# A change to a kernel

A Trainium2 kernel in raw Bass. Each change is traced through the code before it is run; then its result is given, and at the end why.

## The inputs

The reference program's inputs, by name, type and shape:

~~~text
x: float32 [8, 256, 512]
ctx_2048: float32 [8, 256, 512]
L0_xattn_Wq: float32 [512, 512]
L0_xattn_Wk: float32 [128, 512]
L0_xattn_Wv: float32 [128, 512]
L0_xattn_Wfc: float32 [512, 512]
L0_xattn_bfc: float32 [512]
L0_ffn_gate_w: float32 [32, 512]
L0_ffn_Wg: float32 [32, 512, 192]
L0_ffn_Wu: float32 [32, 512, 192]
L0_ffn_Wd: float32 [32, 192, 512]
L0_ffn_cWg: float32 [16, 512, 128]
L0_ffn_cWu: float32 [16, 512, 128]
L0_ffn_cWd: float32 [16, 128, 512]
~~~

## The kernel

This version passes the check below. Parts that the changes do not touch are left out, as marked.

~~~python
from contextlib import ExitStack
import concourse.bass as bass
from concourse import mybir
ALU = mybir.AluOpType
# ... lines 5 to 14 stand in the diff
NB, S = 8, 256
TT = S // P
# ... lines 17 to 28 stand in the diff
        ps = lambda n, s: ctx.enter_context(nc.psum_tensor(n, s, F32))
        sem = lambda n: ctx.enter_context(nc.semaphore(n))
# ... lines 31 to 76 stand in the diff
                unit(1, i * 2)
            unit(6, 0)
            unit(7, 0)
        block = ctx.enter_context(nc.Block())
# ... lines 81 to 129 stand in the diff
            stack_qk(1, 1)
            def unit(u, off):
                b = off + u
                if u < 6:
                    load_ctx(b + 2, u % 2)
                if u < 7:
                    stack_max(b + 1, (u + 1) % 2)
                if u < 6:
                    stack_qk(b + 2, u % 2)
            units(sp, unit)
# ... lines 140 to 205 stand in the diff
                    dve.wait_ge(xt_full, tile + 1)
# ... lines 207 to 398 stand in the diff
TILE = P
NS = (NT * P * K_) // TILE + E_
IL, IS = 192, 128
IW = IL + IS
SMALL = 0.05
NW = 2
def route(nc, gate_w, xs, ident, xd, tabs):
    w4, dest, tok, slot_e, slot_buf, cum_i = tabs
    with ExitStack() as ctx:
        sb = lambda n, s, d: ctx.enter_context(nc.sbuf_tensor(n, s, d))
        ps = lambda n, s: ctx.enter_context(nc.psum_tensor(n, s, F32))
        sem = lambda n: ctx.enter_context(nc.semaphore(n))
        gw = sb("gw", [P, C, E_], F32)
        st6, mv = sb("r_st6", [P, NT, 6], F32), sb("r_mv", [P, NT, 2], F32)
        eps, std, rstd = sb("r_eps", [P, 1], F32), sb("r_std", [P, NT], F32), sb("r_rstd", [P, NT], F32)
        xn = [sb(f"r_xn{i}", [P, D], F32) for i in range(2)]
        xnT = [sb(f"r_xnT{i}", [P, C, P], F32) for i in range(2)]
# ... lines 416 to 425 left out
        row = sb("row", [P, 1], F32)
# ... lines 427 to 435 left out
        sl, cum, base, zero = (sb(n, [P, E_], F32) for n in ("sl", "cum", "base", "zero"))
# ... lines 437 to 449 left out
        gw_loaded, iotas, tri = sem("gw_loaded"), sem("iotas"), sem("tri")
        step = sem("r_step")
        var_ready, std_ready = sem("r_var"), sem("r_std_ready")
        xn_ready, xn_stored = sem("r_xn"), [sem(f"r_stored{i}") for i in range(2)]
        xt_full, xt_empty, lg_full, lg_empty = sem("r_xtf"), sem("r_xte"), sem("r_lgf"), sem("r_lge")
        d4_ready, e4_ready = sem("d4_ready"), sem("e4_ready")
        mask_ready, pos_full, tabs_in, tab_used, tab_full = (sem(n) for n in (
# ... lines 457 to 459 left out
        def _(sp):
            sp.dma_start(gw[:, :, :], gate_w).then_inc(gw_loaded, DMA)
            with sp.Fori(0, NT // 2) as i:
                for p in range(2):
                    t = i * 2 + p
                    sp.wait_ge(xn_ready, t + 1)
                    sp.dma_start(xd[bass.ds(t * P, P), :], xn[p][:, :]).then_inc(xn_stored[p], DMA)
# ... lines 467 to 469 left out
        def _(pool):
            pool.sem_inc(xn_stored[0], DMA)
            pool.sem_inc(xn_stored[1], DMA)
# ... lines 473 to 483 left out
            pool.affine_select(out=upper[:, :], in_=upper[:, :], compare_op=ALU.is_gt, fill=0.0, base=0,
                               pattern=[[1, P]], channel_multiplier=-1).then_inc(tri, 1)
        @block.scalar
        def _(act):
            act.wait_ge(var_ready, 1)
            act.activation(std[:, :], mv[:, :, 1], ACT.Sqrt, bias=eps[:, :]).then_inc(std_ready, 1)
            with act.Fori(0, NT // 2) as i:
                for p in range(2):
                    t = i * 2 + p
                    act.wait_ge(xt_full, t + 3)
                    act.copy(xnT[p][:, :, :], xt_ps[p][:, :].rearrange("p (c t) -> p c t", c=C)).then_inc(xt_empty, 1)
            act.wait_ge(d4_ready, 1)
            act.activation(e4[:, :, :], d4[:, :, :], ACT.Exp).then_inc(e4_ready, 1)
        @block.tensor
        def _(pe):
            pe.sem_inc(xt_full, 2)
            pe.wait_ge(gw_loaded, DMA)
            with pe.Fori(0, NT // 2) as i:
                for p in range(2):
                    t = i * 2 + p
                    pe.wait_ge(xn_ready, t + 1)
# ... lines 505 to 507 left out
                    pe.wait_ge(xt_empty, t + 1)
# ... lines 509 to 529 left out
        def _(dve):
# ... lines 531 to 535 left out
            dve.sem_inc(lg_empty, 2)
            dve.sem_inc(tab_used, K_)
# ... lines 538 to 543 left out
            s.then_inc(var_ready, 1)
            dve.wait_ge(std_ready, 1)
            done(dve.reciprocal(rstd[:, :], std[:, :]))
            def normalise(t, p):
                dve.wait_ge(xt_full, t + 1)
                dve.wait_ge(xn_stored[p], (t - p) * (DMA // 2) + DMA)
                dve.tensor_scalar(xn[p][:, :], xs[:, bass.ds(t, 1), :].rearrange("p a d -> p (a d)"),
                                  mv[:, bass.ds(t, 1), 0], rstd[:, bass.ds(t, 1)], ALU.subtract,
                                  ALU.mult).then_inc(xn_ready, 1)
# ... lines 553 to 571 left out
            dve.tensor_tensor(d4[:, :, :], top[:, :, 0:K_], top[:, :, 0:1].broadcast_to([P, NT, K_]),
                              ALU.subtract).then_inc(d4_ready, 1)
# ... lines 574 to 581 left out
            dve.tensor_tensor(mask[:, :, :], m1[:, :, :], m2[:, :, :], ALU.add).then_inc(mask_ready, 1)
# ... lines 583 to 615 left out
            with dve.Fori(0, NT) as t:
                for k in range(K_):
# ... lines 618 to 621 left out
                    dve.tensor_scalar(ohq[k][:, 1, :], iota_q[:, :], q1, tcol[:, bass.ds(t, 1)], ALU.is_equal,
                                      ALU.mult).then_inc(tabs_in, 1)
# ... lines 624 to 627 left out
def experts(nc, wgu_l, wgu_s, wd_l, wd_s, xs, ident, xd, yd, tabs, out):
    w4, dest, tok, slot_e, slot_buf, cum_i = tabs
    with ExitStack() as ctx:
        sb = lambda n, s, d: ctx.enter_context(nc.sbuf_tensor(n, s, d))
        ps = lambda n, s: ctx.enter_context(nc.psum_tensor(n, s, F32))
        sem = lambda n: ctx.enter_context(nc.semaphore(n))
        GU = sb("GU", [P, NW, C, 2, IW], F32)
# ... lines 635 to 648 left out
        w_loaded = [sem(f"w_loaded{i}") for i in range(NW)]
        experts_ready, slots_done = sem("experts_ready"), sem("slots_done")
        idx_ready, x_loaded = sem("idx_ready"), [sem(f"xg_loaded{i}") for i in range(2)]
        xt_full, xt_empty, gu_full = sem("xt_full2"), sem("xt_empty2"), sem("gu_full")
        sg_ready, a_ready, at_full, at_empty = sem("sg_ready"), sem("a_ready"), sem("at_full"), sem("at_empty")
        y_empty, y_stored = sem("y_empty"), [sem(f"y_stored{i}") for i in range(2)]
        yi_ready, yg_loaded = sem("yi_ready"), [sem(f"yg_loaded{i}") for i in range(2)]
        passed = sem("e_passed")
        yg_used, added, out_stored = sem("yg_used"), sem("added"), sem("out_stored")
        block = ctx.enter_context(nc.Block())
        @block.sync
        def _(sp):
            def load(i, p):
# ... lines 662 to 664 left out
                dst = GU[:, p].rearrange("p c g f -> p (c g) f")
                sp.dma_start(dst[:, :, 0:IL], gl).then_inc(w_loaded[p], DMA)
                sp.dma_start(dst[:, :, IL:IW], gs).then_inc(w_loaded[p], DMA)
                dl = wd_l[bass.ds(e, 1)].rearrange("e r d -> (e r) d")
                ds = wd_s[bass.ds(i, 1)].rearrange("e r d -> (e r) d")
                sp.dma_start(DW[:, p, 0, :], dl[0:P, :]).then_inc(w_loaded[p], DMA)
                sp.dma_start(DW[0:IL - P, p, 1, :], dl[P:IL, :]).then_inc(w_loaded[p], DMA)
                sp.dma_start(DW[:, p, 2, :], ds).then_inc(w_loaded[p], DMA)
            def arrived(i, p):
                sp.wait_ge(w_loaded[p], i * 5 * DMA + 5 * DMA)
                sp.sem_inc(experts_ready, 1)
# ... lines 676 to 685 left out
            with sp.Fori(0, NT) as t:
                sp.wait_ge(added, t * K_ + K_)
                sp.dma_start(out[bass.ds(t * P, P), :],
                             xs[:, bass.ds(t, 1), :].rearrange("p a d -> p (a d)")).then_inc(out_stored, DMA)
            sp.wait_ge(out_stored, NT * DMA)
        @block.gpsimd
        def _(pool):
            with pool.Fori(0, NS // 2) as i:
                for p in range(2):
                    s = i * 2 + p
                    pool.wait_ge(xt_full, s + 1)
                    pool.tensor_copy(idx[p][:, :], tok[:, bass.ds(s, 1)]).then_inc(idx_ready, 1)
                    pool.wait_ge(idx_ready, s + 1)
                    pool.sem_inc(passed, 1)
                    pool.indirect_dma_start(xg[p][:, :], None, xd[:, :], bass.IndirectOffsetOnAxis(idx[p][:, :], 0))\
                        .then_inc(x_loaded[p], DMA)
            for p in range(2):
                pool.wait_ge(y_stored[p], DMA * (NS // 2 + 1))
            with pool.Fori(0, NT // 2) as i:
                for p in range(2):
# ... lines 706 to 710 left out
                    pool.sem_inc(passed, 1)
# ... lines 712 to 722 left out
        def _(act):
            act.sem_inc(y_stored[0], DMA)
            act.sem_inc(y_stored[1], DMA)
            def x_evac(s, p):
                act.wait_ge(xt_full, s + 3)
                act.copy(xT[p][:, :, :], xt_ps[p][:, :].rearrange("p (c t) -> p c t", c=C)).then_inc(xt_empty, 1)
# ... lines 729 to 731 left out
            def y_evac(s, p):
                act.wait_ge(slots_done, s + 1)
                act.wait_ge(y_stored[p], (s - p) * (DMA // 2) + DMA)
                act.copy(yb[p][:, :], y_ps[:, :]).then_inc(y_empty, 1)
                act.wait_ge(y_empty, s + 1)
                act.dma_start(yd[bass.ds(s * TILE, TILE), :], yb[p][:, :]).then_inc(y_stored[p], DMA)
# ... lines 738 to 753 left out
        def _(dve):
# ... lines 755 to 758 left out
            def gated(s, p):
                dve.wait_ge(sg_ready, s + 1)
                dve.tensor_tensor(a[p][:, 0:IL], u_ps[p][:, 0:IL], sg[p][:, 0:IL], ALU.mult)
                dve.scalar_tensor_tensor(a[p][:, IL:IW], u_ps[p][:, IL:IW], SMALL, sg[p][:, IL:IW], ALU.mult,
                                         ALU.mult).then_inc(a_ready, 1)
# ... lines 764 to 771 left out
            dve.sem_inc(yg_used, 2)
            with dve.Fori(0, NT // 2) as i:
                for p in range(2):
                    t = i * 2 + p
                    dve.wait_ge(yg_loaded[p], i * K_ * DMA + K_ * DMA)
                    xt = xs[:, bass.ds(t, 1), :].rearrange("p a d -> p (a d)")
# ... lines 778 to 782 left out
                    dve.sem_inc(yg_used, 1)
        @block.tensor
        def _(pe):
            pe.sem_inc(xt_full, 2)
            def transpose_x(s, p):
                if p is not None:
                    pe.wait_ge(x_loaded[p], (s - p) * (DMA // 2) + DMA)
                for c in range(C):
                    m = pe.transpose(xt_ps[p][:, c * P:(c + 1) * P], xg[p][:, c * P:(c + 1) * P], ident[:, :])
                m.then_inc(xt_full, 1)
            def gate_up(s, p, buf):
                pe.wait_ge(xt_empty, s + 1)
                for ps_, g in ((g_ps, 0), (u_ps, 1)):
                    for c in range(C):
                        m = pe.matmul(ps_[p][:, 0:IW], xT[p][:, c, :],
                                      GU[:, bass.ds(buf, 1), c, g, :].rearrange("p a f -> p (a f)"),
                                      start=(c == 0), stop=(c == C - 1))
                m.then_inc(gu_full, 1)
            def transpose_a(s, p):
                pe.wait_ge(a_ready, s + 1)
                pe.transpose(at_ps[:, 0, :], a[p][:, 0:P], ident[:, :])
                pe.transpose(at_ps[0:IL - P, 1, :], a[p][:, P:IL], ident[:, :])
                pe.transpose(at_ps[:, 2, :], a[p][:, IL:IW], ident[:, :]).then_inc(at_full, 1)
            def down(s, p, buf):
                pe.wait_ge(at_empty, s + 1)
                if not (isinstance(s, int) and s == 0):
                    pe.wait_ge(y_empty, s)
                for c in range(3):
                    rows = slice(0, IL - P) if c == 1 else slice(0, P)
                    m = pe.matmul(y_ps[:, :], aT[p][rows, c, :],
                                  DW[rows, bass.ds(buf, 1), c, :].rearrange("p a d -> p (a d)"),
                                  start=(c == 0), stop=(c == 2))
                m.then_inc(slots_done, 1)
            def slot(s, p, first=False, last=False):
                e = pe.value_load(slot_e[0:1, bass.ds(s, 1)], min_val=0, max_val=E_ - 1)
                buf = pe.value_load(slot_buf[0:1, bass.ds(s, 1)], min_val=0, max_val=NW - 1)
# ... lines 819 to 823 left out
                gate_up(s, p, buf)
                if not first:
                    down(s - 1, 1 - p, pe.value_load(slot_buf[0:1, bass.ds(s - 1, 1)], min_val=0, max_val=NW - 1))
            transpose_x(0, 0)
            slot(0, 0, first=True)
            slot(1, 1)
            with pe.Fori(1, NS // 2 - 1) as i:
                slot(i * 2, 0)
                slot(i * 2 + 1, 1)
            slot(NS - 2, 0)
            slot(NS - 1, 1, last=True)
# ... lines 835 to 843 stand in the diff
        sb = lambda n, s, d: ctx.enter_context(nc.sbuf_tensor(n, s, d))
        xs, ident = sb("xs", [P, NT, D], F32), sb("ident", [P, P], F32)
        tabs = (sb("w4", [P, NT, K_], F32), sb("dest", [P, NT, K_], U32), sb("tok", [P, NS], U32),
                sb("slot_e", [P, NS], I32), sb("slot_buf", [P, NS], I32), sb("cum_i", [P, E_], I32))
        attention(nc, t["x"], t["ctx"], t["wq"], t["wk"], t["wv"], t["wfc"], t["bfc"], xs, ident, qd, kd, md)
        route(nc, t["gate_w"], xs, ident, xd, tabs)
        experts(nc, t["wgu_l"], t["wgu_s"], t["wd_l"], t["wd_s"], xs, ident, xd, yd, tabs, out)
def kernel(**inputs):
    import numpy as np
# ... lines 853 to 859 stand in the diff
        n, _, f = g.shape
        return np.stack([g, u], 1).reshape(n, 2, C, P, f).transpose(0, 3, 2, 1, 4).reshape(n, P, 2 * C, f)
    arrays = {
        "x": a["x"].reshape(NT * P, D),
        "ctx": a["ctx_2048"].transpose(0, 2, 1).reshape(NB, C, P, S).transpose(0, 2, 1, 3),
        "wq": rows_in(a["L0_xattn_Wq"].T[:, order]),
        "wk": rows_in(a["L0_xattn_Wk"].T),
        "wv": rows_in(a["L0_xattn_Wv"].T),
        "wfc": rows_in(a["L0_xattn_Wfc"].T),
        "bfc": np.broadcast_to(a["L0_xattn_bfc"], (P, D)),
        "gate_w": rows_in(a["L0_ffn_gate_w"].T),
# ... lines 871 to 875 left out
    arrays = {f"in_{k}": np.ascontiguousarray(v) for k, v in arrays.items()}
    nc = bacc.Bacc("TRN2", target_bir_lowering=False, num_devices=1)
    t = {k[3:]: nc.dram_tensor(k, v.shape, F32, kind="ExternalInput").ap() for k, v in arrays.items()}
    out = nc.dram_tensor("out_x", (NT * P, D), F32, kind="ExternalOutput").ap()
    build(nc, t, out)
    r = run_bass_kernel_spmd(nc, [arrays], core_ids=[0])
    return r.results[0]["out_x"].reshape(NB, S, D)
~~~

## The check

Each version is built for the chip and then run in the instruction-level simulator with its race detector on. The run must end, and the outputs must be finite and agree with the reference within bounds. A version can fail by a data race, a semaphore race, a deadlock, NaN or inf, wrong values, a read of memory that it has not written, or a refusal by the build. The simulator fills memory that was never written with NaN and refuses most reads of bytes that still belong to an earlier tile.

## Change 1, to the kernel above

~~~diff
--- before.py
+++ after.py
@@ -5,10 +5,10 @@
 ACT = mybir.ActivationFunctionType
 AX = mybir.AxisListType
 F32 = mybir.dt.float32
-F32R = mybir.dt.float32r
 I32 = mybir.dt.int32
 U32 = mybir.dt.uint32
 BF16 = mybir.dt.bfloat16
+F16 = mybir.dt.float16
 P = 128
 D = 512
 C = D // P
@@ -17,12 +17,19 @@
 NT = NB * TT
 H, G, DH = 32, 8, 16
 J = H // 2
-VW = DH + 1
 EPS = 1e-5
 DMA = 16
-ROWS_QK = 3 * DH
-ROWS_ST = ROWS_QK + 2
-BANK = dict(AV0=0, AV1=1, AV2=0, AV3=1, MT=0, XT0=1, XT1=0, QP0=1, QP1=0, KV=1, OT0=0, FC0=1, OT1=0, FC1=1)
+Q_PART = (0, 0, 0, 1, 1, 2)
+K_PART = (0, 1, 2, 0, 1, 0)
+ROWS_QK = DH * len(Q_PART)
+ROWS_ST = ROWS_QK + 3
+NP = 4
+LAG = 3
+QLAG = 4
+GAIN = 15
+def due(j):
+    upto = lambda n: max(0, n * J // (J - QLAG))
+    return range(upto(j - QLAG), upto(j + 1 - QLAG))
 def attention(nc, x_in, ctx_in, wq, wk, wv, wfc, bfc, xs, ident, qd, kd, md):
     with ExitStack() as ctx:
         sb = lambda n, s, d: ctx.enter_context(nc.sbuf_tensor(n, s, d))
@@ -31,46 +38,59 @@
         Wq, Wfc = sb("Wq", [P, C, D], F32), sb("Wfc", [P, C, D], F32)
         Wk, Wv = sb("Wk", [P, C, P], F32), sb("Wv", [P, C, P], F32)
         Bfc = sb("Bfc", [P, D], F32)
+        identb = sb("identb", [P, P], BF16)
         ctxT = [sb(f"ctxT{i}", [P, C, S], F32) for i in range(2)]
         st6 = sb("st6", [P, NT, 6], F32)
         mv = sb("mv", [P, NT, 2], F32)
-        eps = sb("eps", [P, 1], F32)
-        std, rstd, nmean = sb("std", [P, NT], F32), sb("rstd", [P, NT], F32), sb("nmean", [P, NT], F32)
+        eps, gain = sb("eps", [P, 1], F32), sb("gain", [P, 1], F32)
+        std, rstd = sb("std", [P, NT], F32), sb("rstd", [P, NT], F32)
         xn = sb("xn", [P, TT, D], F32)
         xnT = sb("xnT", [P, C, S], F32)
-        qhl = sb("qhl", [P, 2, C * S], F32R)
-        khl = sb("khl", [P, 2, S], F32R)
-        qst = [sb(f"qst{i}", [P, J, S], F32R) for i in range(2)]
-        kst = [sb(f"kst{i}", [P, G, S], F32R) for i in range(2)]
-        va = [sb(f"va{i}", [P, TT, G, VW], F32) for i in range(2)]
-        mx = sb("mx", [P, TT, 2, J], F32)
-        nmh = sb("nmh", [P, TT, H], F32R)
-        nm = sb("nm", [P, TT, 2, H], F32)
-        mts = sb("mts", [P, P], F32R)
+        q3 = sb("q3", [P, 3, C * S], BF16)
+        kv = [sb(f"kv{i}", [P, 4, 2 * S], BF16) for i in range(2)]
+        res = [sb(f"res{i}", [P, 2 * S], F32) for i in range(3)]
+        qst = [sb(f"qst{i}", [P, H, S], BF16) for i in range(2)]
+        kst = [sb(f"kst{i}", [P, G, S], BF16) for i in range(2)]
+        mx = sb("mx", [P, TT, H], F32)
+        mres = sb("mres", [P, TT, H], F32)
+        nm = sb("nm", [P, TT, 3, H], BF16)
+        mts = sb("mts", [3 * H, S], BF16)
         pt = [sb(f"pt{i}", [P, 2, TT, S], F32) for i in range(2)]
-        rec = [sb(f"rec{i}", [P, TT, 8, 1], F32) for i in range(2)]
+        ph = [sb(f"ph{i}", [P, 2, TT, S], F16) for i in range(NP)]
+        pl = [sb(f"pl{i}", [P, 2, TT, S], F16) for i in range(NP)]
+        rec = [sb(f"rec{i}", [P, TT * C, 1], F32) for i in range(2)]
+        av = [sb(f"av{i}", [P, TT * C, DH], F32) for i in range(2)]
         o = sb("o", [P, TT, D], F32)
         oT = [sb(f"oT{i}", [P, C, P], F32) for i in range(2)]
         s1 = [ps(f"s1{i}", [P, TT, S]) for i in range(2)]
         stp = [ps(f"stp{i}", [P, 2, TT, S]) for i in range(2)]
         work = [ps(f"work{i}", [P, 512]) for i in range(2)]
-        x_loaded, w_loaded, passed = sem("x_loaded"), sem("w_loaded"), sem("passed")
+        flat = lambda bank: bank[:, :, :].rearrange("p t s -> p (t s)")
+        mt_bank = flat(s1[0]).bitcast(BF16)[0:3 * H, 0:S]
+        XT, QP, KV = (flat(s1[1]), flat(s1[0])), (flat(s1[1]), flat(s1[0])), flat(s1[1])
+        OT, FC = work[0], work[1]
+        w_loaded, passed = sem("w_loaded"), sem("passed")
+        x_loaded = [sem(f"x_loaded{n}") for n in range(4)]
         c_loaded = [sem(f"c_loaded{i}") for i in range(2)]
         ident_ready, set_up = sem("ident_ready"), sem("set_up")
         stats, var_ready, std_ready, rstd_ready = sem("stats"), sem("var_ready"), sem("std_ready"), sem("rstd_ready")
         xn_ready, xb_ready = sem("xn_ready"), sem("xb_ready")
         xt_full, qp_full, kv_full, mt_full = sem("xt_full"), sem("qp_full"), sem("kv_full"), sem("mt_full")
         ot_full, fc_full = sem("ot_full"), sem("fc_full")
-        xt_empty, qp_empty, kv_empty, mt_empty = sem("xt_empty"), sem("qp_empty"), sem("kv_empty"), sem("mt_empty")
+        xt_empty, pr_empty, mt_empty = sem("xt_empty"), sem("pr_empty"), sem("mt_empty")
         av_empty, ot_empty, fc_empty = sem("av_empty"), sem("ot_empty"), sem("fc_empty")
-        hi_ready, kl_ready = sem("hi_ready"), sem("kl_ready")
+        hi_ready, mid_ready, lo_ready = sem("hi_ready"), sem("mid_ready"), sem("lo_ready")
         qk_stored, stack_ready = sem("qk_stored"), sem("stack_ready")
         s1_ready, max_done = sem("s1_ready"), sem("max_done")
-        nmh_done, nm_done = sem("nmh_done"), sem("nm_done")
+        nm_step, nm_done = sem("nm_step"), sem("nm_done")
         m_stored, m_ready = sem("m_stored"), sem("m_ready")
-        st_ready, exp_done, av_done = sem("st_ready"), sem("exp_done"), sem("av_done")
-        rec_done = sem("rec_done")
-        bank = lambda name: work[BANK[name]]
+        st_ready, ph_done, exp_done, pl_done, av_done = (
+            sem("st_ready"), sem("ph_done"), sem("exp_done"), sem("pl_done"), sem("av_done"))
+        rec_done, sum_done = sem("rec_done"), sem("sum_done")
+        def parts(par, n):
+            if n == 2:
+                return [kv[par][:, l, :] for l in range(3)]
+            return [q3[:, l, n * 512:(n + 1) * 512] for l in range(3)]
         def units(eng, unit):
             with eng.Fori(0, 3) as i:
                 unit(0, i * 2)
@@ -81,49 +101,40 @@
         @block.sync
         def _(sp):
             xv = x_in.rearrange("(n t p) d -> n p t d", n=4, p=P)
-            for n in range(4):
-                sp.dma_start(xs[:, 4 * n:4 * n + 4, :], xv[n]).then_inc(x_loaded, DMA)
+            sp.dma_start(xs[:, 0:4, :], xv[0]).then_inc(x_loaded[0], DMA)
             sp.dma_start(Wq[:, :, :], wq).then_inc(w_loaded, DMA)
-            sp.dma_start(Wk[:, :, :], wk).then_inc(w_loaded, DMA)
-            sp.dma_start(Wv[:, :, :], wv).then_inc(w_loaded, DMA)
-            sp.dma_start(Wfc[:, :, :], wfc).then_inc(w_loaded, DMA)
-            sp.dma_start(Bfc[:, :], bfc).then_inc(w_loaded, DMA)
             def load_ctx(b, par):
                 src = ctx_in[bass.ds(b, 1)].rearrange("b p c t -> (b p) c t")
                 sp.dma_start(ctxT[par][:, :, :], src).then_inc(c_loaded[par], DMA)
+            sp.dma_start(Wk[:, :, :], wk).then_inc(w_loaded, DMA)
+            sp.dma_start(Wv[:, :, :], wv).then_inc(w_loaded, DMA)
+            load_ctx(0, 0)
+            for n in range(1, 4):
+                sp.dma_start(xs[:, 4 * n:4 * n + 4, :], xv[n]).then_inc(x_loaded[n], DMA)
+            load_ctx(1, 1)
+            sp.dma_start(Wfc[:, :, :], wfc).then_inc(w_loaded, DMA)
+            sp.dma_start(Bfc[:, :], bfc).then_inc(w_loaded, DMA)
             def stack_qk(b, par):
-                sp.wait_ge(qp_empty, b * 2 + 2)
-                sp.sem_inc(passed, 1)
-                sp.wait_ge(kl_ready, b + 1)
+                sp.wait_ge(lo_ready, b * 3 + 6)
                 sp.sem_inc(passed, 1)
                 q_b = qd[bass.ds(b, 1)].rearrange("b p l n -> (b p) l n")
                 k_b = kd[bass.ds(b, 1)].rearrange("b p l n -> (b p) l n")
-                sp.dma_start(q_b, qhl[:, :, :].bitcast(F32)).then_inc(qk_stored, DMA)
-                sp.dma_start(k_b, khl[:, :, :].bitcast(F32)).then_inc(qk_stored, DMA)
+                sp.dma_start(q_b, q3[:, :, :]).then_inc(qk_stored, DMA)
+                sp.dma_start(k_b, kv[par][:, 0:3, 0:S]).then_inc(qk_stored, DMA)
                 sp.wait_ge(qk_stored, b * 2 * DMA + 2 * DMA)
-                q_v = qd[bass.ds(b, 1)].rearrange("b (r h d) l n -> (b r) d l h n", r=2, d=DH)
-                k_v = kd[bass.ds(b, 1)].rearrange("b (g d) l n -> (b d) l g n", d=DH)
-                for r in range(2):
-                    for row, l in enumerate((0, 0, 1)):
-                        at = 64 * r + DH * row
-                        dst = qst[par][at:at + DH, :, :].bitcast(F32).rearrange("d (h c) t -> d h (c t)", c=C)
-                        sp.dma_start(dst, q_v[r, :, l]).then_inc(stack_ready, DMA)
-                    for row, l in enumerate((0, 1, 0)):
-                        at = 64 * r + DH * row
-                        sp.dma_start(kst[par][at:at + DH, :, :].bitcast(F32), k_v[:, l]).then_inc(stack_ready, DMA)
+                q_v = qd[bass.ds(b, 1)].rearrange("b (g d) l n -> (b l) d g n", d=DH)
+                k_v = kd[bass.ds(b, 1)].rearrange("b (g d) l n -> (b l) d g n", d=DH)
+                for row, (ql, kl) in enumerate(zip(Q_PART, K_PART)):
+                    rows = slice(DH * row, DH * row + DH)
+                    dst = qst[par][rows, :, :].rearrange("d (g c) t -> d g (c t)", c=C)
+                    sp.dma_start(dst, q_v[ql]).then_inc(stack_ready, DMA)
+                    sp.dma_start(kst[par][rows, :, :], k_v[kl]).then_inc(stack_ready, DMA)
             def stack_max(b, par):
                 sp.wait_ge(mt_empty, b + 1)
-                m_b = md[bass.ds(b, 1)].rearrange("b l r j (t q) -> b t (l r j) q", t=TT)
-                m_b = m_b.rearrange("b t n q -> (b t) n q")
-                for t in range(TT):
-                    sp.dma_start(m_b[t], mts[t * 2 * H:(t + 1) * 2 * H, :].bitcast(F32)).then_inc(m_stored, DMA)
-                sp.wait_ge(m_stored, b * 2 * DMA + 2 * DMA)
-                m_v = md[bass.ds(b, 1)].rearrange("b l r j t -> (b r) l j t")
-                for r in range(2):
-                    at = 64 * r + ROWS_QK
-                    sp.dma_start(qst[par][at:at + 2, :, :].bitcast(F32), m_v[r]).then_inc(m_ready, DMA)
-            load_ctx(0, 0)
-            load_ctx(1, 1)
+                sp.dma_start(md[bass.ds(b, 1)].rearrange("b l h s -> (b l h) s"), mts[:, :]).then_inc(m_stored, DMA)
+                sp.wait_ge(m_stored, b * DMA + DMA)
+                sp.dma_start(qst[par][ROWS_QK:ROWS_ST, :, :], md[bass.ds(b, 1)].rearrange("b l h s -> (b l) h s"))\
+                  .then_inc(m_ready, DMA)
             sp.wait_ge(set_up, 1)
             stack_qk(0, 0)
             stack_max(0, 0)
@@ -140,66 +151,102 @@
         @block.gpsimd
         def _(pool):
             pool.memset(ident[:, :], 0.0).then_inc(ident_ready, 1)
-            pool.wait_ge(ident_ready, 1)
-            pool.affine_select(out=ident[:, :], in_=ident[:, :], compare_op=ALU.not_equal, fill=1.0, base=0,
-                               pattern=[[-1, P]], channel_multiplier=1).then_inc(ident_ready, 1)
+            pool.memset(identb[:, :], 0.0).then_inc(ident_ready, 1)
+            pool.wait_ge(ident_ready, 2)
+            for eye in (ident, identb):
+                pool.affine_select(out=eye[:, :], in_=eye[:, :], compare_op=ALU.not_equal, fill=1.0, base=0,
+                                   pattern=[[-1, P]], channel_multiplier=1).then_inc(ident_ready, 1)
             for i in range(2):
-                pool.memset(kst[i][:, :, :].bitcast(F32), 1.0)
-                m = pool.memset(va[i][:, :, :, :], 1.0)
+                pool.memset(kst[i][:, :, :], 1.0)
+                m = pool.memset(kv[i][:, 3, :], 1.0)
             m.then_inc(set_up, 1)
             pool.wait_ge(w_loaded, 5 * DMA)
-            with pool.Fori(0, NT) as tile:
-                pool.wait_ge(xn_ready, tile + 1)
-                xt = xs[:, bass.ds(tile, 1), :].rearrange("p a d -> p (a d)")
-                pool.tensor_tensor(xt, xt, Bfc[:, :], ALU.add).then_inc(xb_ready, 1)
+            pool.sem_inc(pl_done, 2)
+            pool.sem_inc(lo_ready, 3)
+            def add_bias(b):
+                for t in range(TT):
+                    tile = b * TT + t
+                    pool.wait_ge(xn_ready, tile + 1)
+                    xt = xs[:, bass.ds(tile, 1), :].rearrange("p a d -> p (a d)")
+                    pool.tensor_tensor(xt, xt, Bfc[:, :], ALU.add).then_inc(xb_ready, 1)
+            def low_part(b, par, n):
+                pool.wait_ge(mid_ready, b * 3 + n + 1)
+                two, three = parts(par, n)[1:]
+                pool.tensor_tensor(three, res[n][:, :], two, ALU.subtract).then_inc(lo_ready, 1)
+            for b in range(2):
+                for n in range(3):
+                    low_part(b, b, n)
+                add_bias(b)
+            def unit(u, off):
+                b = off + u
+                for j in range(J):
+                    pool.wait_ge(exp_done, b * J + j + 3)
+                    pool.tensor_tensor(pl[j % NP][:, :, :, :], pt[j % 2][:, :, :, :], ph[j % NP][:, :, :, :],
+                                       ALU.subtract).then_inc(pl_done, 1)
+                if u < 6:
+                    add_bias(b + 2)
+                    for n in range(3):
+                        low_part(b + 2, u % 2, n)
+            units(pool, unit)
         @block.scalar
         def _(act):
-            act.wait_ge(var_ready, 1)
-            act.activation(std[:, :], mv[:, :, 1], ACT.Sqrt, bias=eps[:, :]).then_inc(std_ready, 1)
-            act.sem_inc(ot_empty, 2)
+            for k in range(4):
+                act.wait_ge(var_ready, k + 1)
+                act.activation(std[:, 4 * k:4 * k + 4], mv[:, 4 * k:4 * k + 4, 1], ACT.Sqrt,
+                               bias=eps[:, :]).then_inc(std_ready, 1)
+            act.sem_inc(ot_empty, 1)
             act.sem_inc(exp_done, 2)
-            def project_evac(b):
+            def project_evac(b, par):
                 for t in range(TT):
                     act.wait_ge(xt_full, b * TT + t + 3)
-                    src = bank(f"XT{t}")[:, :].rearrange("p (c t) -> p c t", c=C)
+                    src = XT[t].rearrange("p (c t) -> p c t", c=C)
                     act.copy(xnT[:, :, t * P:(t + 1) * P], src).then_inc(xt_empty, 1)
+                if not (isinstance(b, int) and b == 0):
+                    act.wait_ge(qk_stored, b * 2 * DMA)
                 for n in range(2):
                     act.wait_ge(qp_full, b * 2 + n + 1)
-                    act.copy(qhl[:, 0, n * 512:(n + 1) * 512], bank(f"QP{n}")[:, :]).then_inc(hi_ready, 1)
+                    act.copy(parts(par, n)[0], QP[n]).then_inc(hi_ready, 1)
+                    act.wait_ge(pr_empty, b * 3 + n + 1)
+                    act.copy(parts(par, n)[1], res[n][:, :]).then_inc(mid_ready, 1)
                 act.wait_ge(kv_full, b + 1)
-                act.copy(khl[:, 0, :], bank("KV")[:, 0:S]).then_inc(hi_ready, 1)
-            project_evac(0)
-            project_evac(1)
+                act.copy(parts(par, 2)[0], KV).then_inc(hi_ready, 1)
+                act.wait_ge(pr_empty, b * 3 + 3)
+                act.copy(parts(par, 2)[1], res[2][:, :]).then_inc(mid_ready, 1)
+            project_evac(0, 0)
+            project_evac(1, 1)
             def unit(u, off):
                 b = off + u
                 for j in range(J):
                     act.wait_ge(st_ready, b * J + j + 1)
                     act.wait_ge(av_done, b * J + j + 1)
-                    act.activation(pt[j % 2][:, :, :, :], stp[j % 2][:, :, :, :], ACT.Exp,
+                    act.activation(ph[j % NP][:, :, :, :], stp[j % 2][:, :, :, :], ACT.Exp, bias=gain[:, :],
+                                   scale=DH ** -0.5).then_inc(ph_done, 1)
+                    act.wait_ge(pl_done, b * J + j + 1)
+                    act.activation(pt[j % 2][:, :, :, :], stp[j % 2][:, :, :, :], ACT.Exp, bias=gain[:, :],
                                    scale=DH ** -0.5).then_inc(exp_done, 1)
                 if u < 6:
-                    project_evac(b + 2)
+                    project_evac(b + 2, u % 2)
                 for t in range(TT):
                     act.wait_ge(ot_full, b * TT + t + 1)
-                    act.copy(oT[t][:, :, :], bank(f"OT{t}")[:, :].rearrange("p (c t) -> p c t", c=C))\
-                       .then_inc(ot_empty, 1)
+                    act.copy(oT[t][:, :, :], OT[:, :].rearrange("p (c t) -> p c t", c=C)).then_inc(ot_empty, 1)
             units(act, unit)
         @block.vector
         def _(dve):
             dve.sem_inc(max_done, 2)
-            dve.sem_inc(fc_empty, 2)
+            dve.sem_inc(fc_empty, 1)
             dve.memset(eps[:, :], EPS)
-            for t in range(NT):
-                dve.wait_ge(x_loaded, DMA * 4)
-                dve.bn_stats(st6[:, t, :], xs[:, t, :]).then_inc(stats, 1)
-            for t in range(NT):
-                dve.wait_ge(stats, t + 1)
-                m = dve.bn_aggr(mv[:, t, :], st6[:, t, :])
-            m.then_inc(var_ready, 1)
-            dve.wait_ge(std_ready, 1)
-            dve.reciprocal(rstd[:, :], std[:, :]).then_inc(rstd_ready, 1)
-            dve.wait_ge(rstd_ready, 1)
-            dve.wait_ge(var_ready, 1)
+            dve.memset(gain[:, :], GAIN * 0.6931471805599453)
+            def statistics(k):
+                dve.wait_ge(x_loaded[k], DMA)
+                for t in range(4 * k, 4 * k + 4):
+                    dve.bn_stats(st6[:, t, :], xs[:, t, :]).then_inc(stats, 1)
+                for t in range(4 * k, 4 * k + 4):
+                    dve.wait_ge(stats, t + 1)
+                    m = dve.bn_aggr(mv[:, t, :], st6[:, t, :])
+                m.then_inc(var_ready, 1)
+                dve.wait_ge(std_ready, k + 1)
+                dve.reciprocal(rstd[:, 4 * k:4 * k + 4], std[:, 4 * k:4 * k + 4]).then_inc(rstd_ready, 1)
+                dve.wait_ge(rstd_ready, k + 1)
             def normalise(b):
                 for t in range(TT):
                     tile = b * TT + t
@@ -207,192 +254,200 @@
                     dve.tensor_scalar(xn[:, t, :], xs[:, bass.ds(tile, 1), :].rearrange("p a d -> p (a d)"),
                                       mv[:, bass.ds(tile, 1), 0], rstd[:, bass.ds(tile, 1)],
                                       ALU.subtract, ALU.mult).then_inc(xn_ready, 1)
-            def low_parts(b, par):
-                for n in range(2):
-                    dve.wait_ge(hi_ready, b * 3 + n + 1)
-                    half = slice(n * 512, (n + 1) * 512)
-                    dve.tensor_tensor(qhl[:, 1, half], bank(f"QP{n}")[:, :], qhl[:, 0, half].bitcast(F32),
-                                      ALU.subtract).then_inc(qp_empty, 1)
-                dve.wait_ge(hi_ready, b * 3 + 3)
-                dve.tensor_tensor(khl[:, 1, :], bank("KV")[:, 0:S], khl[:, 0, :].bitcast(F32),
-                                  ALU.subtract).then_inc(kl_ready, 1)
-                dve.wait_ge(set_up, 1)
-                dve.tensor_copy(va[par][:, :, :, 0:DH],
-                                bank("KV")[:, S:2 * S].rearrange("p (t g d) -> p t g d", t=TT, g=G))\
-                   .then_inc(kv_empty, 1)
+            def residue(b, par, n):
+                dve.wait_ge(hi_ready, b * 3 + n + 1)
+                dve.wait_ge(lo_ready, b * 3 + n + 1)
+                dve.tensor_tensor(res[n][:, :], KV if n == 2 else QP[n], parts(par, n)[0],
+                                  ALU.subtract).then_inc(pr_empty, 1)
             def row_max(b, j):
                 for r in range(2):
                     dve.wait_ge(s1_ready, b * H + 2 * j + r + 1)
-                    dve.tensor_reduce(mx[:, :, r, j:j + 1], s1[r][:, :, :], AX.X, ALU.max).then_inc(max_done, 1)
+                    dve.tensor_reduce(mx[:, :, 2 * j + r:2 * j + r + 1], s1[r][:, :, :], AX.X, ALU.max)\
+                       .then_inc(max_done, 1)
             def split_max(b):
                 dve.wait_ge(max_done, b * H + H + 2)
-                m_v = mx[:, :, :, :].rearrange("p t r j -> p t (r j)")
-                dve.tensor_scalar(nmh[:, :, :], m_v, -1.0, None, ALU.mult).then_inc(nmh_done, 1)
-                dve.wait_ge(nmh_done, b + 1)
-                dve.tensor_copy(nm[:, :, 0, :], nmh[:, :, :].bitcast(F32))
-                dve.scalar_tensor_tensor(nm[:, :, 1, :], m_v, -1.0, nmh[:, :, :].bitcast(F32), ALU.mult,
-                                         ALU.subtract).then_inc(nm_done, 1)
+                dve.tensor_scalar(nm[:, :, 0, :], mx[:, :, :], -1.0, None, ALU.mult).then_inc(nm_step, 1)
+                dve.wait_ge(nm_step, b * 3 + 1)
+                dve.scalar_tensor_tensor(mres[:, :, :], mx[:, :, :], -1.0, nm[:, :, 0, :], ALU.mult,
+                                         ALU.subtract).then_inc(nm_step, 1)
+                dve.wait_ge(nm_step, b * 3 + 2)
+                dve.tensor_copy(nm[:, :, 1, :], mres[:, :, :]).then_inc(nm_step, 1)
+                dve.wait_ge(nm_step, b * 3 + 3)
+                dve.tensor_tensor(nm[:, :, 2, :], mres[:, :, :], nm[:, :, 1, :], ALU.subtract).then_inc(nm_done, 1)
             def max_evac(b):
                 dve.wait_ge(mt_full, b + 1)
-                dve.tensor_copy(mts[:, :], bank("MT")[:, 0:P]).then_inc(mt_empty, 1)
-            def weigh(b, q):
-                dve.wait_ge(av_done, b * J + 4 * q + 6)
-                v = bank(f"AV{q}")[:, 0:TT * 8 * VW].rearrange("p (t h v) -> p t h v", t=TT, h=8)
-                dve.reciprocal(rec[q % 2][:, :, :, :], v[:, :, :, DH:VW]).then_inc(rec_done, 1)
-                dve.wait_ge(rec_done, b * 4 + q + 1)
-                dst = o[:, :, q * P:(q + 1) * P].rearrange("p t (h d) -> p t h d", h=8)
-                dve.tensor_tensor(dst, v[:, :, :, 0:DH], rec[q % 2][:, :, :, :].broadcast_to([P, TT, 8, DH]),
-                                  ALU.mult).then_inc(av_empty, 1)
+                dve.tensor_copy(mts[:, :], mt_bank).then_inc(mt_empty, 1)
+            def weigh(b, g):
+                dve.wait_ge(av_done, b * J + 2 * g + 2 + NP)
+                v = work[g % 2][:, :].rearrange("p (h l d) -> p h l d", l=4, d=DH)
+                dve.reciprocal(rec[g % 2][:, :, :], v[:, :, 3, 0:1]).then_inc(rec_done, 1)
+                dve.tensor_reduce(av[g % 2][:, :, :].unsqueeze(3), v[:, :, 0:3, :].rearrange("p h l d -> p h d l"),
+                                  AX.X, ALU.add).then_inc(sum_done, 1)
+                dve.wait_ge(rec_done, b * G + g + 1)
+                dve.wait_ge(sum_done, b * G + g + 1)
+                dst = o[:, :, g * 64:(g + 1) * 64].rearrange("p t (h d) -> p t h d", h=C)
+                dve.tensor_tensor(dst, av[g % 2][:, :, :].rearrange("p (t h) d -> p t h d", t=TT),
+                                  rec[g % 2][:, :, :].rearrange("p (t h) d -> p t h d", t=TT)
+                                  .broadcast_to([P, TT, C, DH]), ALU.mult).then_inc(av_empty, 1)
+            statistics(0)
             normalise(0)
-            low_parts(0, 0)
+            normalise(1)
+            for b in range(2):
+                for n in range(3):
+                    residue(b, b, n)
+            for k in range(1, 4):
+                statistics(k)
             for j in range(J):
                 row_max(0, j)
             split_max(0)
             max_evac(0)
-            normalise(1)
-            low_parts(1, 1)
             def unit(u, off):
                 b = off + u
                 if u < 6:
                     normalise(b + 2)
                 for j in range(J):
                     if u < 7:
-                        row_max(b + 1, j)
-                    if j % 4 == 1 and j > 4:
-                        weigh(b, j // 4 - 1)
-                weigh(b, 3)
+                        for m in due(j):
+                            row_max(b + 1, m)
+                    if j % 2 and j >= 5:
+                        weigh(b, (j - 5) // 2)
                 if u < 7:
                     split_max(b + 1)
                     max_evac(b + 1)
+                weigh(b, 6)
                 if u < 6:
-                    low_parts(b + 2, u % 2)
+                    residue(b + 2, u % 2, 0)
+                    residue(b + 2, u % 2, 1)
+                weigh(b, 7)
+                if u < 6:
+                    residue(b + 2, u % 2, 2)
                 for t in range(TT):
                     tile = b * TT + t
                     dve.wait_ge(xb_ready, tile + 1)
                     dve.wait_ge(fc_full, tile + 1)
                     xt = xs[:, bass.ds(tile, 1), :].rearrange("p a d -> p (a d)")
-                    dve.tensor_tensor(xt, bank(f"FC{t}")[:, :], xt, ALU.add).then_inc(fc_empty, 1)
+                    dve.tensor_tensor(xt, FC[:, :], xt, ALU.add).then_inc(fc_empty, 1)
             units(dve, unit)
         @block.tensor
         def _(pe):
-            pe.sem_inc(av_done, 2)
+            pe.sem_inc(av_done, NP)
             pe.sem_inc(xt_full, 2)
-            pe.wait_ge(ident_ready, 2)
+            pe.wait_ge(ident_ready, 4)
             pe.wait_ge(w_loaded, 5 * DMA)
-            def project(b, par):
+            def transpose_x(b):
                 for t in range(TT):
                     pe.wait_ge(xn_ready, b * TT + t + 1)
-                    if t:
-                        free_for_xt1(b)
+                    if t and not (isinstance(b, int) and b < 2):
+                        pe.wait_ge(mt_empty, b)
                     for c in range(C):
-                        m = pe.transpose(bank(f"XT{t}")[:, c * P:(c + 1) * P], xn[:, t, c * P:(c + 1) * P],
-                                         ident[:, :])
+                        m = pe.transpose(XT[t][:, c * P:(c + 1) * P], xn[:, t, c * P:(c + 1) * P], ident[:, :])
                     m.then_inc(xt_full, 1)
+            def project_q(b):
                 pe.wait_ge(xt_empty, b * TT + TT)
                 for n in range(2):
                     for k in range(2):
                         oc = 2 * n + k
                         for c in range(C):
-                            m = pe.matmul(bank(f"QP{n}")[:, k * S:(k + 1) * S], Wq[:, c, oc * P:(oc + 1) * P],
+                            m = pe.matmul(QP[n][:, k * S:(k + 1) * S], Wq[:, c, oc * P:(oc + 1) * P],
                                           xnT[:, c, :], start=(c == 0), stop=(c == C - 1))
                     m.then_inc(qp_full, 1)
+            def project_kv(b, par):
                 pe.wait_ge(c_loaded[par], (b - par) * (DMA // 2) + DMA)
-                pe.wait_ge(qp_empty, b * 2 + 1)
-                w = bank("KV")
+                pe.wait_ge(pr_empty, b * 3 + 1)
                 for c in range(C):
-                    pe.matmul(w[:, 0:S], Wk[:, c, :], ctxT[par][:, c, :], start=(c == 0), stop=(c == C - 1))
+                    pe.matmul(KV[:, 0:S], Wk[:, c, :], ctxT[par][:, c, :], start=(c == 0), stop=(c == C - 1))
                 for t in range(TT):
                     for c in range(C):
-                        m = pe.matmul(w[:, S + t * P:S + (t + 1) * P], ctxT[par][:, c, t * P:(t + 1) * P],
+                        m = pe.matmul(KV[:, S + t * P:S + (t + 1) * P], ctxT[par][:, c, t * P:(t + 1) * P],
                                       Wv[:, c, :], start=(c == 0), stop=(c == C - 1))
                 m.then_inc(kv_full, 1)
-            def free_for_xt1(b):
-                if not (isinstance(b, int) and b == 0):
-                    pe.wait_ge(mt_empty, b)
             def scores_for_max(b, par, j):
                 if j == 0:
                     pe.wait_ge(stack_ready, b * 12 * DMA + 12 * DMA)
                 for r in range(2):
                     pe.wait_ge(max_done, b * H + 2 * j + r + 1)
-                    rows = slice(64 * r, 64 * r + ROWS_QK)
                     for t in range(TT):
-                        m = pe.matmul(s1[r][:, t, :], qst[par][rows, j, t * P:(t + 1) * P],
-                                      kst[par][rows, j // 2, :], start=True, stop=True)
+                        m = pe.matmul(s1[r][:, t, :], qst[par][0:ROWS_QK, 2 * j + r, t * P:(t + 1) * P],
+                                      kst[par][0:ROWS_QK, j // 2, :], start=True, stop=True)
                     m.then_inc(s1_ready, 1)
             def scores(b, par, j):
                 if j == 0:
-                    pe.wait_ge(m_ready, b * 2 * DMA + 2 * DMA)
+                    pe.wait_ge(m_ready, b * DMA + DMA)
                 pe.wait_ge(exp_done, b * J + j + 1)
                 for r in range(2):
-                    rows = slice(64 * r, 64 * r + ROWS_ST)
                     for t in range(TT):
-                        m = pe.matmul(stp[j % 2][:, r, t, :], kst[par][rows, j // 2, t * P:(t + 1) * P],
-                                      qst[par][rows, j, :], start=True, stop=True)
+                        m = pe.matmul(stp[j % 2][:, r, t, :], kst[par][0:ROWS_ST, j // 2, t * P:(t + 1) * P],
+                                      qst[par][0:ROWS_ST, 2 * j + r, :], start=True, stop=True)
                 m.then_inc(st_ready, 1)
             def values(b, par, j):
-                q = j // 4
+                g = j // 2
                 if j == 0:
-                    pe.wait_ge(ot_empty, b * TT + 2)
-                elif j == 4:
-                    pe.wait_ge(fc_empty, b * TT + 2)
-                elif j % 4 == 0:
-                    pe.wait_ge(av_empty, b * 4 + q - 1)
-                w = bank(f"AV{q}")[:, 0:TT * 8 * VW].rearrange("p (t h v) -> p t h v", t=TT, h=8)
-                pe.wait_ge(exp_done, b * J + j + 3)
+                    pe.wait_ge(ot_empty, b * TT + 1)
+                elif j == 2:
+                    pe.wait_ge(fc_empty, b * TT + 1)
+                elif j % 2 == 0:
+                    pe.wait_ge(av_empty, b * G + g - 1)
+                w = work[g % 2][:, :].rearrange("p (t h l d) -> p t h l d", t=TT, h=C, l=4)
+                pe.wait_ge(pl_done, b * J + j + 3)
                 for r in range(2):
                     for t in range(TT):
                         for k in range(TT):
-                            m = pe.matmul(w[:, t, 2 * (j % 4) + r, :], pt[j % 2][:, r, k, t * P:(t + 1) * P],
-                                          va[par][:, k, j // 2, :], start=(k == 0), stop=(k == TT - 1))
+                            for part in (ph, pl):
+                                m = pe.matmul(w[:, t, 2 * (j % 2) + r], part[j % NP][:, r, k, t * P:(t + 1) * P],
+                                              kv[par][:, :, S + k * P + g * DH:S + k * P + (g + 1) * DH],
+                                              start=(k == 0 and part is ph), stop=(k == TT - 1 and part is pl))
                 m.then_inc(av_done, 1)
             def transpose_max(b):
                 pe.wait_ge(nm_done, b + 1)
-                pe.transpose(bank("MT")[:, 0:P], nm[:, :, :, :].rearrange("p t l h -> p (t l h)"),
-                             ident[:, :]).then_inc(mt_full, 1)
+                for t in range(TT):
+                    m = pe.transpose(mt_bank[:, t * P:(t + 1) * P], nm[:, t].rearrange("p l h -> p (l h)"),
+                                     identb[:, :])
+                m.then_inc(mt_full, 1)
             def project_out(b):
-                pe.wait_ge(av_empty, b * 4 + 4)
+                pe.wait_ge(av_empty, b * G + G)
                 for t in range(TT):
                     if t:
-                        pe.wait_ge(ot_empty, b * TT + t + 2)
+                        pe.wait_ge(ot_empty, b * TT + t + 1)
                     for c in range(C):
-                        m = pe.transpose(bank(f"OT{t}")[:, c * P:(c + 1) * P], o[:, t, c * P:(c + 1) * P],
-                                         ident[:, :])
+                        m = pe.transpose(OT[:, c * P:(c + 1) * P], o[:, t, c * P:(c + 1) * P], ident[:, :])
                     m.then_inc(ot_full, 1)
                     if t:
-                        pe.wait_ge(fc_empty, b * TT + t + 2)
-                    pe.wait_ge(ot_empty, b * TT + t + 3)
+                        pe.wait_ge(fc_empty, b * TT + t + 1)
+                    pe.wait_ge(ot_empty, b * TT + t + 2)
                     for c in range(C):
-                        m = pe.matmul(bank(f"FC{t}")[:, :], oT[t][:, c, :], Wfc[:, c, :], start=(c == 0),
-                                      stop=(c == C - 1))
+                        m = pe.matmul(FC[:, :], oT[t][:, c, :], Wfc[:, c, :], start=(c == 0), stop=(c == C - 1))
                     m.then_inc(fc_full, 1)
-            project(0, 0)
+            for b in range(2):
+                if b:
+                    pe.wait_ge(pr_empty, 3)
+                transpose_x(b)
+                project_q(b)
+                project_kv(b, b)
+            pe.wait_ge(pr_empty, 6)
             for j in range(J):
                 scores_for_max(0, 0, j)
-            pe.wait_ge(qp_empty, 2)
             transpose_max(0)
-            pe.wait_ge(kv_empty, 1)
-            project(1, 1)
-            pe.wait_ge(qp_empty, 4)
-            pe.wait_ge(kv_empty, 2)
+            pe.wait_ge(mt_empty, 1)
             def unit(u, off):
                 b = off + u
                 for j in range(J):
+                    scores(b, u % 2, j)
                     if u < 7:
-                        scores_for_max(b + 1, (u + 1) % 2, j)
-                    scores(b, u % 2, j)
-                    if j:
-                        values(b, u % 2, j - 1)
+                        for m in due(j):
+                            scores_for_max(b + 1, (u + 1) % 2, m)
+                    if j >= LAG:
+                        values(b, u % 2, j - LAG)
+                if u < 7:
+                    transpose_max(b + 1)
+                values(b, u % 2, J - 3)
+                if u < 6:
+                    transpose_x(b + 2)
+                values(b, u % 2, J - 2)
+                if u < 6:
+                    project_q(b + 2)
                 values(b, u % 2, J - 1)
-                if u < 7:
-                    pe.wait_ge(av_empty, b * 4 + 3)
-                    transpose_max(b + 1)
                 if u < 6:
-                    pe.wait_ge(av_empty, b * 4 + 4)
-                    project(b + 2, u % 2)
-                    pe.wait_ge(qp_empty, b * 2 + 6)
-                    pe.wait_ge(kv_empty, b + 3)
-                elif u == 6:
-                    pe.wait_ge(mt_empty, b + 2)
+                    project_kv(b + 2, u % 2)
                 project_out(b)
             units(pe, unit)
 E_, K_ = 32, 4
@@ -835,9 +890,9 @@
             transpose_a(NS - 1, 1)
             down(NS - 1, 1, pe.value_load(slot_buf[0:1, bass.ds(NS - 1, 1)], min_val=0, max_val=NW - 1))
 def build(nc, t, out):
-    qd = nc.dram_tensor("qd", (NB, P, 2, C * S), F32, kind="Internal").ap()
-    kd = nc.dram_tensor("kd", (NB, P, 2, S), F32, kind="Internal").ap()
-    md = nc.dram_tensor("md", (NB, 2, 2, J, S), F32, kind="Internal").ap()
+    qd = nc.dram_tensor("qd", (NB, P, 3, C * S), BF16, kind="Internal").ap()
+    kd = nc.dram_tensor("kd", (NB, P, 3, S), BF16, kind="Internal").ap()
+    md = nc.dram_tensor("md", (NB, 3, H, S), BF16, kind="Internal").ap()
     xd = nc.dram_tensor("xd", (NT * P, D), F32, kind="Internal").ap()
     yd = nc.dram_tensor("yd", (NS * TILE, D), F32, kind="Internal").ap()
     with ExitStack() as ctx:
@@ -853,7 +908,7 @@
     import concourse.bacc as bacc
     from concourse.bass_utils import run_bass_kernel_spmd
     a = {k: np.asarray(v) for k, v in inputs.items()}
-    order = np.arange(D).reshape(C, C, 2, DH).transpose(1, 2, 0, 3).reshape(-1)
+    order = np.arange(D).reshape(G, C, DH).transpose(1, 0, 2).reshape(-1)
     def rows_in(w):
         return w.reshape(C, P, -1).transpose(1, 0, 2)
     def gate_up(g, u):
~~~

### Trace

1. Hunks in order.
- Constants: F32R and VW go, F16 is new, `Q_PART`/`K_PART` give 96 rows (99 with the maxima), and `NP = 4`, `LAG`, `QLAG`, `GAIN`, `due(j)` are new.
- Buffers: bf16 `q3`, `kv`, `qst`, `kst`, `nm`, `mts`; fp32 `res`, `mres`, `av`; fp16 `ph`, `pl`; PSUM names `XT`, `QP`, `KV`, `mt_bank` on `s1`, and `OT`, `FC` on `work`.
- Semaphores: `x_loaded[n]`, `pr_empty`, `mid_ready`, `lo_ready`, `pl_done`, `ph_done`, `nm_step`, `sum_done`.
- SP: load order, six row pairs per stack, one maxima store and one load.
- Pool: `identb`, ones in `kv[i][:, 3]`, `add_bias`, `low_part`, `pl`.
- ACT: four Sqrt calls in a loop, `project_evac` with hi and mid copies, two Exp calls per j.
- DVE: `statistics(k)` in four pieces, `residue`, new `split_max` and `weigh`, new start-up order.
- PE: project split in three, new unit order.
- DRAM: `qd`, `kd`, `md` shapes; `order` of the Wq columns.

2. Space. Among the largest items are `qst` 2 × 32 × 256 × 2 = 32768 bytes, `xs` 32768, `Wq` and `Wfc` 16384, and `pt`, `ph`, `pl` 8192 each. With the rest the sum is near 172 KB per partition, far under about 208 KiB. PSUM: `s1` 2 banks, `stp` 4, `work` 2, which makes 8. It fits.

3. Is the index map right? `order` puts chunk c, partition g*16+d on head 4g+c. The stack destination `(g c)` has head 4g+c, and `j // 2` equals (2j+r)//4. The `values` output slot `2 * (j % 2) + r` lands in `o` at g*64. `due(4)` is {0}, `due(15)` is {14, 15}, and 0 to 15 are covered once. Consistent.

4. Start-up on SP. `xs[:, 0:4]` increments `x_loaded[0]`, and the five weights bring `w_loaded` to 80, which PE and Pool wait for as `5 * DMA`. SP then waits `set_up` 1 (Pool, after the memsets) and, in `stack_qk(0, 0)`, `lo_ready` 6. Pool adds 3 up front, so this asks for the three `low_part(0, ...)` calls.

5. Start-up on PE. `ident_ready` gets two memsets and two selects, 4 in all, as waited. `transpose_x(0)` waits `xn_ready` 1 and 2, and for t = 1 the integer test skips `mt_empty`. It brings `xt_full` from 2 to 4. `project_q(0)` then waits `xt_empty` 2, which only ACT's `project_evac(0, 0)` increments.

6. Start-up on DVE. `statistics(0)` waits `x_loaded[0]` 16, runs the bn operations, and `m.then_inc(var_ready, 1)` gives `var_ready` = 1. It waits `std_ready` 1, which ACT supplies for k = 0. `normalise(0)` waits `xt_full` 1 and 2, already there from PE's `sem_inc(xt_full, 2)`. `normalise(1)` waits 3 and 4, which step 5 supplies without ACT. DVE then reaches `residue(0, 0, 0)`:
`dve.wait_ge(hi_ready, b * 3 + n + 1)`, that is `hi_ready` 1. The calls `for k in range(1, 4): statistics(k)` stand after all six residues.

7. Start-up on ACT. Its first lines are
`for k in range(4):`
`act.wait_ge(var_ready, k + 1)`
followed by the Sqrt. k = 0 passes with `var_ready` = 1. k = 1 waits for `var_ready` 2. Who can provide it? The only increment in `attention` is the last `bn_aggr` of each `statistics(k)`, so the second comes from `statistics(1)`. In DVE's stream that follows `residue(1, 1, 2)`.

8. Can `hi_ready` reach 1 by another way? Its only increments are the copies in `project_evac`, `act.copy(parts(par, n)[0], QP[n]).then_inc(hi_ready, 1)` and the `KV` one. Both stand on ACT after the four-trip loop. There is no `sem_inc(hi_ready, ...)`. The initial credits are `ot_empty` and `exp_done` on ACT, `max_done` and `fc_empty` on DVE, `av_done` and `xt_full` on PE, and `pl_done` and `lo_ready` on Pool. None helps.

9. So the cycle is: ACT at k = 1 needs `var_ready` 2 from DVE's `statistics(1)`; DVE stands at `residue(0, 0, 0)` for `hi_ready` 1 from ACT's `project_evac(0, 0)`. Each engine issues its stream in order (the PSUM page of the Trainium skill calls the ScalarE and VectorE queues strict FIFO), and a wait holds what stands behind it. No timing changes this. PE also stays at `xt_empty` 2, Pool at `mid_ready` 1 after its credits, and SP at `lo_ready` 6.

10. Could something earlier fail? Before the stop only loads, memsets, the first statistics, four normalised tiles and the transposes of two tiles run. `eps` is written by DVE before `var_ready` 1, which orders ACT's read. `mv` is ordered through `var_ready`, `std_ready` and `rstd_ready`. `xn[:, 0]` is rewritten by tile 2 only after `xt_full` 3. XT0 and XT1 are different banks and nobody reads them yet. No race is seen.

11. Remaining places, briefly. `ph[j % 4]` is rewritten after `av_done` bJ+j+1 with a credit of 4, so the values of j-4 are done. `pt[j % 2]` waits for `pl_done` with a credit of 2. `transpose_x(b + 2)` at t = 1 waits `mt_empty` b+2 before it reuses `s1[0]`. `scores_for_max(b + 1, 0)` reuses `s1` behind `stack_ready`, which follows `residue(b + 1, ·, 2)` through `lo_ready`. `work` is guarded by `av_empty`, `ot_empty` and `fc_empty`. These close.

12. Build legality. The transposes into `mt_bank` are bf16 in and out with even runs of 128, so each pair fills an aligned word, as the skill's PSUM page requires. The matmul of fp16 `ph` with bf16 `kv` mixes two 2-byte dtypes; the Trainium skill does not say it is refused. `unsqueeze` and the F32 to BF16 `bitcast` rest on the builder, which is a small residual risk for H.

13. Weighing. The ACT/DVE cycle at start-up is certain on every schedule and comes before any output exists. The forecast is that the simulator stops with ACT waiting on `var_ready` 2 and DVE on `hi_ready` 1. A build refusal is the only competitor, and no printed line points to one.

Verdict before the run: it deadlocks (chance of passing: 3 in 100).

### Result

The version deadlocked.

~~~text
DeadlockException: Deadlock detected!
simulate(): machine quiescent with 53 timeline(s) still parked — deadlock:
  core 0 I-1161: parked on SemWait { wait: SyncWait { sync_type: semaphore, id: 128, ant_name: Some("hi_ready"), wait_mode: sem_ge_imm, wait_value: Some(1), wait_reg: None }, receive_overhead_ns: 11 }
  core 0 I-2140: parked on SemWait { wait: SyncWait { sync_type: semaphore, id: 122, ant_name: Some("xt_empty"), wait_mode: sem_ge_imm, wait_value: Some(2), wait_reg: None }, receive_overhead_ns: 29 }
  core 0 I-276: parked on SemWait { wait: SyncWait { sync_type: semaphore, id: 129, ant_name: Some("mid_ready"), wait_mode: sem_ge_imm, wait_value: Some(1), wait_reg: None }, receive_overhead_ns: 35 }
[cut]
~~~

## Trying a fix

Step 9 already has the cycle. The message's `hi_ready` 1 is DVE's wait in `residue(0, 0, 0)`, `xt_empty` 2 is PE's and `mid_ready` 1 is Pool's. The list is cut before ACT's `var_ready` 2. ACT must take its Sqrt calls in DVE's order.

~~~diff
--- before.py
+++ after.py
@@ -191,8 +191,9 @@
         @block.scalar
         def _(act):
-            for k in range(4):
+            def deviation(k):
                 act.wait_ge(var_ready, k + 1)
                 act.activation(std[:, 4 * k:4 * k + 4], mv[:, 4 * k:4 * k + 4, 1], ACT.Sqrt,
                                bias=eps[:, :]).then_inc(std_ready, 1)
+            deviation(0)
             act.sem_inc(ot_empty, 1)
             act.sem_inc(exp_done, 2)
@@ -215,4 +216,6 @@
             project_evac(0, 0)
             project_evac(1, 1)
+            for k in range(1, 4):
+                deviation(k)
             def unit(u, off):
                 b = off + u
~~~

ACT now needs only `var_ready` 1 before both evacuations, so `hi_ready` reaches 6 and DVE gets to `statistics(1)`. The second evacuation waits for `qk_stored` 32, which SP supplies after `lo_ready` 6. Counts and space stay the same. The remaining waits of the pipeline close on paper, but nothing after start-up has run yet, so a hidden race or wrong values in the new splits remain possible. Chance of passing: 80 in 100.

The patched version passed the check.

The pass confirms that start-up and every later wait close in the simulator, with finite outputs within bounds; the patched version was not run on a chip. The patch cures the fault: `deviation(0)` comes before the evacuations and the other three after them, as on DVE. No part of the change is lost; only the last three Sqrt calls stand later on ACT. Calling `statistics(1)` to `statistics(3)` before the residues would break the circle too.

## Why change 1 failed

A wait holds everything behind it on its engine, as step 9 says, and the code has no increment outside the circle, so the order of the two streams decides the case. A chip would hang too (not run).

On ACT the earlier kernel had one `var_ready` wait, fed by statistics of all tiles before any normalising.

The trace in hindsight. The forecast of a deadlock was right, and steps 7 to 9 decided it.

Step 10 is false in "only loads, memsets, the first statistics, four normalised tiles and the transposes of two tiles run": the first Sqrt, the first reciprocal and Pool's two `affine_select` calls run as well. Its conclusion stands.

The result settles step 12's doubt about the build: this version was built and reached the simulator, mixed fp16 and bf16 operands included. The pass of the patched version bears out step 11's closings only for the simulator.

To carry over. When a step is cut into pieces that two engines exchange by semaphore, write both engines' orders side by side and check that no piece waits for one the other engine has placed behind a wait on later work of the first.
